# A change to a kernel

A Trainium2 kernel in Tile. Each change is traced through the code before it is run; then its result is given, and at the end why.

## The inputs

The reference program's inputs, by name, type and shape:

~~~text
x: float32 [32, 100, 128]
ctx_1024: float32 [32, 1444, 128]
mask_Bx1xSxS2_ik1: int32 [32, 1, 100, 1444]
mask_BxSxS2_ik1: int32 [32, 100, 1444]
mask_B_ik0: int32 [32]
g_xattn: float32 [4]
g_ffn: float32 [4]
L0_xattn_Wq: float32 [128, 128]
L0_xattn_bq: float32 [128]
L0_xattn_Wk: float32 [128, 128]
L0_xattn_bk: float32 [128]
L0_xattn_Wv: float32 [128, 128]
L0_xattn_bv: float32 [128]
L0_xattn_Wo: float32 [128, 128]
L0_xattn_bo: float32 [128]
L0_ffn_router_w: float32 [8, 128]
L0_ffn_rg: float32 [8, 128, 512]
L0_ffn_ru: float32 [8, 128, 512]
L0_ffn_rd: float32 [8, 512, 128]
L0_ffn_sg: float32 [128, 1024]
L0_ffn_su: float32 [128, 1024]
L0_ffn_sd: float32 [1024, 128]
L1_xattn_W_v: float32 [8, 8]
L1_xattn_W_o: float32 [128, 128]
L1_ffn_gw: float32 [128, 32]
L1_ffn_gb: float32 [32]
L1_ffn_w1: float32 [32, 128, 64]
L1_ffn_b1: float32 [32, 64]
L1_ffn_w3: float32 [32, 128, 64]
L1_ffn_b3: float32 [32, 64]
L1_ffn_w2: float32 [32, 64, 128]
L1_ffn_b2: float32 [32, 128]
L1_ffn_sw1: float32 [128, 128]
L1_ffn_sb1: float32 [128]
L1_ffn_sw3: float32 [128, 128]
L1_ffn_sb3: float32 [128]
L1_ffn_sw2: float32 [128, 128]
L1_ffn_sb2: float32 [128]
L2_xattn_Wq: float32 [128, 128]
L2_xattn_bq: float32 [128]
L2_xattn_Wk: float32 [128, 128]
L2_xattn_bk: float32 [128]
L2_xattn_Wv: float32 [128, 128]
L2_xattn_bv: float32 [128]
L2_xattn_ln_gamma: float32 [128]
L2_xattn_ln_beta: float32 [128]
L2_ffn_router_w: float32 [8, 128]
L2_ffn_gate_w: float32 [8, 352, 128]
L2_ffn_up_w: float32 [8, 352, 128]
L2_ffn_down_w: float32 [8, 128, 352]
L3_xattn_Wq: float32 [128, 128]
L3_xattn_Wk: float32 [128, 128]
L3_xattn_Wv: float32 [128, 128]
L3_xattn_Wo: float32 [128, 128]
L3_ffn_W_r: float32 [128, 128]
L3_ffn_W_k: float32 [128, 128]
L3_ffn_W_v: float32 [128, 128]
L3_ffn_mu_r: float32 [128]
L3_ffn_mu_k: float32 [128]
~~~

## The kernel

This version passes the check below. Parts that the changes do not touch are left out, as marked.

~~~python
from contextlib import ExitStack
import concourse.bass as bass
import concourse.tile as tile
from concourse import mybir
# ... lines 5 to 10 stand in the diff
PSUM = bass.MemoryType.PSUM
P = 128
B, S, D = 32, 100, 128
S2 = 1444
NQ = 4
QTR = S2 // NQ
# ... lines 17 to 23 stand in the diff
LN_EPS = 1e-5
F32_EPS = 1.1920928955078125e-07
NEG = -3.0e38
# ... lines 27 to 40 stand in the diff
    def __init__(self, tc, ctx, ins, out):
        self.tc, self.nc, self.ins, self.out = tc, tc.nc, ins, out
        nc = self.nc
        keep = ctx.enter_context(tc.tile_pool(name="keep", bufs=1))
        self.stat = ctx.enter_context(tc.tile_pool(name="stat", bufs=2))
        self.small = ctx.enter_context(tc.tile_pool(name="small", bufs=4))
        self.x = keep.tile([S, B, D], F32, name="x")
        nc.sync.dma_start(self.x, ins["x"].rearrange("b s d -> s b d"))
        self.cst = keep.tile([P, NCONST], F32, name="cst")
        nc.sync.dma_start(self.cst, ins["cst"])
        self.cols = keep.tile([P, NCOLS], F32, name="cols")
        nc.sync.dma_start(self.cols, ins["cols"])
        self.rows = keep.tile([P, NROWS], F32, name="rows")
        nc.sync.dma_start(self.rows, ins["rows"].partition_broadcast(P))
        lens = keep.tile([P, B], I32, name="lens")
        nc.sync.dma_start(lens, ins["lens"].partition_broadcast(P))
        self.lens = keep.tile([P, B], F32, name="lens_f")
        nc.vector.tensor_copy(self.lens, lens)
        self.tg = keep.tile([P, 8], F32, name="tg")
        nc.scalar.activation(self.tg, self.row("g_xattn", 8), AF.Tanh)
        self.ones = keep.tile([S, S], F32, name="ones")
        nc.vector.memset(self.ones, 1.0)
        self.mv = keep.tile([S, B, 2], F32, name="mv")
        self.ident = self.const("ident")
        for b in range(B):
            self.moments(b)
    def col(self, name, i=0):
        o, _ = COLS[name]
        return self.cols[:, o + i : o + i + 1]
    def row(self, name, n=None, p=P):
        o, w = ROWS[name]
        return self.rows[:p, o : o + (n or w)]
    def const(self, name, p=P):
        o, w = CONSTS[name]
        return self.cst[:p, o : o + w]
    def gate_x(self, layer):
        return self.tg[:S, layer : layer + 1]
    def gate_f(self, layer):
        return self.tg[:S, 4 + layer : 5 + layer]
    def load(self, pool, name, shape, src=None):
        t = pool.tile(shape, F32, name=f"w_{name}")
        self.nc.gpsimd.dma_start(t, self.ins[name] if src is None else src)
        return t
    def moments(self, b):
        st = self.small.tile([S, 6], F32, name="bnst")
        self.nc.vector.bn_stats(st, self.x[:, b, :])
        self.nc.vector.bn_aggr(self.mv[:, b, :], st)
    def inv_sqrt(self, var, eps, tag, scale=1.0):
        nc = self.nc
        v = self.stat.tile([S, B], F32, name=f"{tag}_v")
        nc.vector.tensor_scalar(v, var, scale, eps, ALU.mult, ALU.add)
        nc.scalar.activation(v, v, AF.Sqrt)
        r = self.stat.tile([S, B], F32, name=f"{tag}_r")
        nc.vector.reciprocal(r, v)
        return r
    def normed(self, b, rstd):
        xn = self.small.tile([S, D], F32, name="xn")
        self.nc.vector.tensor_scalar(
# ... lines 99 to 105 stand in the diff
            once, two, sp, ptp = pool("one", 1), pool("two", 2), pool("s", 8), pool("pt", 4)
            ps_s, ps_t = pool("pss", 4, space=PSUM), pool("pst", 2, space=PSUM)
            ps_v, ps_m = pool("psv", 1, space=PSUM), pool("psm", 1, space=PSUM)
            rstd = self.inv_sqrt(self.mv[:, :, 1], LN_EPS, "ln")
            gate = self.gate_x(layer)
# ... lines 111 to 148 stand in the diff
                xt = two.tile([P, S], F32, name="xt")
# ... lines 150 to 184 stand in the diff
                        nc.tensor.matmul(
                            pv[: KT[t], t - t0, :], ct[:, t * P : t * P + KT[t]], w["v"],
                            start=True, stop=True,
                        )
                    full = 4 if KT[t0 + 3] == P else 3
                    parts = [(P, t0, t0 + full)]
# ... lines 191 to 311 stand in the diff
                    evacuate(ex[:, :full, :], pt[:, :full, :])
                    if full < 4:
                        evacuate(ex[: KT[-1], 3, :], pt[: KT[-1], 3, :])
                    for t in range(t0, t0 + 4):
                        nc.tensor.matmul(
                            po, ex[: KT[t], t - t0, :], st["v"][: KT[t], t, :],
                            start=(t == 0), stop=(t == NT - 1),
                        )
                    yield
                dn = self.small.tile([S, 1], F32, name="dn1")
                nc.vector.scalar_tensor_tensor(
                    dn, st["neg"], 1e38, st["den"], ALU.is_lt, ALU.mult
                )
# ... lines 325 to 347 stand in the diff
        for b in range(B):
            st = self.small.tile([S, 6], F32, name="bnst")
            nc.vector.bn_stats(st, cx[:, b, :])
            nc.vector.bn_aggr(mv[:, b, :], st)
        rstd = self.inv_sqrt(mv[:, :, 1], LN_EPS, "cln")
        for b0 in range(0, B, GB):
            t = pool.tile([S, GB, D], F32, name="cn")
            for b in range(b0, b0 + GB):
                nc.vector.tensor_scalar(
                    t[:, b - b0, :], cx[:, b, :], mv[:, b, 0:1], rstd[:, b : b + 1], ALU.subtract, ALU.mult
                )
            spread = lambda r: r.unsqueeze(1).to_broadcast([S, GB, D])
            nc.gpsimd.tensor_tensor(t, t, spread(self.row("gamma", p=S)), ALU.mult)
            nc.gpsimd.tensor_tensor(t, t, spread(self.row("beta", p=S)), ALU.add)
            xs = self.x[:, b0 : b0 + GB, :]
            nc.vector.scalar_tensor_tensor(xs, t, gate, xs, ALU.mult, ALU.add)
            for b in range(b0, b0 + GB):
                self.moments(b)
    def ffn_pools(self, layer, es):
        pool = lambda n, k, **kw: es.enter_context(
            self.tc.tile_pool(name=f"f{layer}_{n}", bufs=k, **kw)
        )
        self.f1, self.f2, self.f3 = pool("one", 1), pool("two", 2), pool("three", 3)
        self.pg, self.pu = pool("pg", 2, space=PSUM), pool("pu", 2, space=PSUM)
        self.po, self.pm = pool("po", 2, space=PSUM), pool("pm", 2, space=PSUM)
    def misc(self):
        return self.pm.tile([P, 512], F32, name="misc", tag="m")
    def normed_t(self, squares=None):
        nc = self.nc
        rstd = self.inv_sqrt(self.mv[:, :, 1], LN_EPS, "ln")
        xt = self.f1.tile([P, B * S], F32, name="xt")
        for g in range(NG):
            ps = self.misc()
            for i in range(GB):
                b = g * GB + i
                xn = self.normed(b, rstd)
                nc.tensor.transpose(ps[:, i * S : (i + 1) * S], xn, self.ident[:S, :S])
                if squares is not None:
                    sq = self.small.tile([S, D], F32, name="sq")
# ... lines 387 to 389 left out
    def router(self, xt, wr, n):
# ... lines 391 to 393 left out
        for b0 in range(0, B, nb):
            ps = self.misc()
# ... lines 396 to 402 left out
    def spread(self, t, g, n):
# ... lines 404 to 416 left out
    def top_k(self, pool, s, g, n, k, tag):
# ... lines 418 to 421 left out
        for i in range(k):
# ... lines 423 to 432 left out
            if i < k - 1:
                flat = lambda t: t.rearrange("p g n -> p (g n)")
# ... lines 435 to 446 left out
        ps = self.misc()
# ... lines 448 to 451 left out
    def add_back(self, layer, g, ot, last=False):
        nc = self.nc
        ps = self.misc()
# ... lines 455 to 468 left out
        todo = None
# ... lines 470 to 494 left out
    def ffn0(self, w):
        nc = self.nc
        E, K, CAP = 8, 2, int(1.25 * B * S / 8)
# ... lines 498 to 513 left out
            cnt = self.f1.tile([S, B * E], F32, name="cnt")
# ... lines 515 to 555 left out
    def ffn1(self, w):
        nc = self.nc
        E, K, G, KG = 32, 4, 8, 4
        N = E // G
        with ExitStack() as es:
# ... lines 561 to 563 left out
            with self.tc.tile_pool(name="f1_route", bufs=1) as rp:
# ... lines 565 to 581 left out
            for g in range(NG):
                cols = slice(g * GT, (g + 1) * GT)
# ... lines 584 to 600 left out
    def ffn2(self, w):
        nc = self.nc
        E, CH = 8, [(0, 128), (128, 128), (256, 96)]
        with ExitStack() as es:
            self.ffn_pools(2, es)
            xt = self.normed_t()
            lg = self.router(xt, w["r"], E)
            wt = self.weights_t(self.top_k(self.f1, lg, B, E, 1, "t2"), E)
            for g in range(NG):
                xg = xt[:, g * GT : (g + 1) * GT]
                own = {}
                def unit(e, i, g=g, xg=xg, own=own):
# ... lines 613 to 617 left out
                    at, n = CH[i]
# ... lines 619 to 626 left out
    def ffn3(self, w):
        nc = self.nc
        with ExitStack() as es:
            self.ffn_pools(3, es)
            xt = self.normed_t()
            rest = self.f1.tile([P, 2], F32, name="rest")
            o = COLS["mu_r"][0]
            nc.vector.tensor_scalar(rest, self.cols[:, o : o + 2], -1.0, 1.0, ALU.mult, ALU.add)
            for g in range(NG):
# ... lines 636 to 638 left out
                for i, mu in enumerate(("mu_r", "mu_k")):
                    m = self.f2.tile([P, GB, S], F32, name=mu)
                    nc.gpsimd.memset(m[:, :, 0:1], 0.0)
                    nc.vector.tensor_scalar(
                        m[:, :, 1:], x3[:, :, : S - 1], rest[:, i : i + 1], None, ALU.mult
                    )
                    mf = m.rearrange("p b t -> p (b t)")
                    nc.vector.scalar_tensor_tensor(mf, xg, self.col(mu), mf, ALU.mult, ALU.add)
# ... lines 647 to 655 left out
                nc.vector.tensor_tensor(ka, ka, ka, ALU.mult)
                v = self.po.tile([P, GT], F32, name="out")
                nc.tensor.matmul(v, w["v"], ka, start=True, stop=True)
                ot = self.f2.tile([P, GT], F32, name="ot")
                nc.vector.tensor_tensor(ot, rs, v, ALU.mult)
                self.add_back(3, g, ot, last=True)
@with_exitstack
def tile_gated_cross_attention_stack(ctx: ExitStack, tc: tile.TileContext, ins: dict, out: bass.AP):
    m = Model(tc, ctx, ins, out)
    def weights(layer, attention, ffn):
# ... lines 666 to 673 stand in the diff
            "sel8": ("sel8", [8, 8, P], None),
            "sg": ("F0_sg", [P, 1024], None),
            "su": ("F0_su", [P, 1024], None),
            "sd": ("F0_sd", [P, 8, P], ins["F0_sd"].rearrange("(c p) h -> p c h", p=P)),
            "rg": ("F0_rg", [P, 8, 512], ins["F0_rg"].rearrange("e d i -> d e i")),
# ... lines 679 to 689 stand in the diff
            "w3": ("F1_w3", [P, 2048], None),
            "w2": ("F1_w2", [P, 16, P], None),
            "b2": ("F1_b2", [32, P], None),
            "sw1": ("F1_sw1", sq, None),
# ... lines 694 to 700 stand in the diff
            "r": ("F2_r", [P, 8], None),
            "sel8": ("sel8", [8, 8, P], None),
            "gate": ("F2_gate", [P, 8, 352], None),
# ... lines 704 to 724 stand in the diff
            o[h * DK : (h + 1) * DK, h * DK : (h + 1) * DK] = w.T
        return o
    a = {
        "x": i["x"],
        "ctxT": i["ctx_1024"].transpose(0, 2, 1),
        "mask1": i["mask_Bx1xSxS2_ik1"],
        "mask2": i["mask_BxSxS2_ik1"],
        "lens": i["mask_B_ik0"],
    }
# ... lines 734 to 751 stand in the diff
    a["F1_gw"] = i["L1_ffn_gw"]
    a["F1_w1"] = i["L1_ffn_w1"].transpose(1, 0, 2).reshape(D, 2048)
    a["F1_w3"] = i["L1_ffn_w3"].transpose(1, 0, 2).reshape(D, 2048)
    a["F1_w2"] = i["L1_ffn_w2"].reshape(16, P, D).transpose(1, 0, 2)
    a["F1_b2"] = i["L1_ffn_b2"]
    for n in ("sw1", "sw3", "sw2"):
        a[f"F1_{n}"] = i[f"L1_ffn_{n}"]
    a["F2_r"] = i["L2_ffn_router_w"].T
    a["F2_gate"] = i["L2_ffn_gate_w"].transpose(2, 0, 1)
    a["F2_up"] = i["L2_ffn_up_w"].transpose(2, 0, 1)
    down = np.zeros((8, 384, D), i["L2_ffn_down_w"].dtype)
    down[:, :352] = i["L2_ffn_down_w"].transpose(0, 2, 1)
    a["F2_down"] = down.reshape(8, 3, P, D).transpose(2, 0, 1, 3)
    for n in "rkv":
        a[f"F3_{n}"] = i[f"L3_ffn_W_{n}"].T
    cst = np.zeros((P, NCONST), np.float32)
    cst[:, 0:128] = np.eye(P)
    cst[:, 128:132] = (np.arange(P)[:, None] % 32) // DK == np.arange(NSET)
    cst[:S, 132:232] = np.triu(np.ones((S, S)))
    cst[:, 232:264] = np.arange(32, 0, -1)
    a["cst"] = cst
    a["sel8"] = np.repeat(np.eye(8, dtype=np.float32)[:, :, None], P, 2)
    a["sel32"] = np.repeat(np.eye(32, dtype=np.float32), 64, 1).reshape(32, 16, P)
    return {k: np.ascontiguousarray(v) for k, v in a.items()}
def kernel(**inputs):
# ... lines 777 to 780 left out
    ins = {
# ... lines 782 to 789 left out
~~~

## The check

Each version is built for the chip and then run in the instruction-level simulator with its race detector on. The run must end, and the outputs must be finite and agree with the reference within bounds. A version can fail by a data race, a semaphore race, a deadlock, NaN or inf, wrong values, a read of memory that it has not written, or a refusal by the build. The simulator fills memory that was never written with NaN and refuses most reads of bytes that still belong to an earlier tile. Tile gives a tile its slot at its first write; tiles of one tag take their slots in the order in which the code first writes them, while other ready work may be reordered; a deadlock over slots is found when the kernel is built.

## Change 1, to the kernel above

~~~diff
--- before.py
+++ after.py
@@ -5,6 +5,7 @@
 from concourse._compat import with_exitstack
 F32 = mybir.dt.float32
 I32 = mybir.dt.int32
+BF16 = mybir.dt.bfloat16
 AF = mybir.ActivationFunctionType
 ALU = mybir.AluOpType
 AX = mybir.AxisListType
@@ -17,7 +18,10 @@
 NT = -(-S2 // P)
 KT = [min(P, S2 - t * P) for t in range(NT)]
 NSET, NCG, DK = 4, 4, 8
-VPAD = D + 32 - DK
+VC = 32 + DK
+VW = NCG * VC + DK
+NCH = 3
+CH = [0, 482, 964, S2]
 GB = 4
 NG = B // GB
 GT = GB * S
@@ -27,14 +31,14 @@
 COLS = {
     "L0_bq": (0, 1), "L0_bk": (1, 1), "L2_bq": (2, 1), "L2_bk": (3, 1),
     "L1_sb1": (4, 1), "L1_sb3": (5, 1), "L1_sb2": (6, 1), "mu_r": (7, 1), "mu_k": (8, 1),
-    "L1_b1": (9, 16), "L1_b3": (25, 16),
+    "L1_b1": (9, 16), "L1_b3": (25, 16), "L0_bv": (41, 1),
 }
-NCOLS = 41
+NCOLS = 42
 ROWS = {
-    "L0_bv": (0, 128), "L0_bo": (128, 128), "L2_bv": (256, 128), "gamma": (384, 128),
-    "beta": (512, 128), "L1_gb": (640, 32), "g_xattn": (672, 4), "g_ffn": (676, 4),
+    "L0_bo": (0, 128), "L2_bv": (128, 128), "gamma": (256, 128), "beta": (384, 128), "L1_gb": (512, 32),
+    "g_xattn": (544, 4), "g_ffn": (548, 4),
 }
-NROWS = 680
+NROWS = 552
 CONSTS = {"ident": (0, 128), "qmask": (128, 4), "tri": (132, 100), "rev": (232, 32)}
 NCONST = 264
 class Model:
@@ -99,7 +103,314 @@
             xn, self.x[:, b, :], self.mv[:, b, 0:1], rstd[:, b : b + 1], ALU.subtract, ALU.mult
         )
         return xn
-    def attention(self, layer, w, scale, bq=None, bk=None, bv=None, bo=None, one_head=False):
+    def heads_attention(self, layer, w, scale, bq=None, bk=None, bv=None, bo=None):
+        nc, tc = self.nc, self.tc
+        E = mybir.EngineType
+        with ExitStack() as es:
+            pool = lambda n, k, **kw: es.enter_context(tc.tile_pool(name=f"a{layer}_{n}", bufs=k, **kw))
+            once, two, three, xp = pool("one", 1), pool("two", 2), pool("three", 3), pool("ex", 3)
+            ps, pvp = pool("ps", 7, space=PSUM), pool("pv", 1, space=PSUM)
+            bank = lambda n, dt=F32: ps.tile([P, 512 if dt == F32 else 1024], dt, name=n, tag="s")
+            rstd = self.inv_sqrt(self.mv[:, :, 1], LN_EPS, "ln")
+            gate = self.gate_x(layer)
+            qm = once.tile([P, NSET, S], F32, name="qm")
+            nc.vector.tensor_scalar(
+                qm, self.const("qmask").unsqueeze(2).to_broadcast([P, NSET, S]), scale, None, ALU.mult
+            )
+            oneb = once.tile([P, P], BF16, name="oneb")
+            nc.vector.memset(oneb, 1.0)
+            idb = once.tile([P, P], BF16, name="idb")
+            nc.vector.tensor_copy(idb, self.ident)
+            vts = [once.tile([P, NT, VW], F32, name=f"v{i}") for i in range(2)]
+            for v in vts:
+                nc.gpsimd.memset(v, 1.0)
+            mxs = [once.tile([S, NSET, P], BF16, name=f"mexp{i}") for i in range(2)]
+            for m in mxs:
+                nc.gpsimd.memset(m, 0.0)
+            if layer == 3:
+                iota = once.tile([P, S2], F32, name="iota")
+                nc.gpsimd.iota(
+                    iota, [[1, S2]], base=0, channel_multiplier=0, allow_small_or_imprecise_dtypes=True
+                )
+                key = once.tile([P, NT], F32, name="key")
+                nc.gpsimd.iota(
+                    key, [[P, NT]], base=0, channel_multiplier=1, allow_small_or_imprecise_dtypes=True
+                )
+            st = [{} for _ in range(B)]
+            def load(b):
+                t = st[b]
+                t["ct"] = three.tile([P, S2], F32, name="ct")
+                nc.sync.dma_start(t["ct"], self.ins["ctxT"][b])
+                t["ck"] = t["ct"]
+                if layer == 1:
+                    t["mi"] = two.tile([S, S2], I32, name="mi")
+                    nc.sync.dma_start(t["mi"], self.ins["mask1"][b, 0])
+                    t["mti"] = two.tile([P, NT * S], I32, name="mti")
+                    nc.sync.dma_start(t["mti"], self.ins["mask1T"][b])
+            def masks(b):
+                t = st[b]
+                if layer == 1:
+                    t["mask"] = two.tile([S, S2], F32, name="mask")
+                    t["cnt"] = self.small.tile([S, 1], F32, name="cnt")
+                    nc.vector.tensor_scalar(
+                        t["mask"], t["mi"], 0.0, 0.0, ALU.not_equal, ALU.add, accum_out=t["cnt"]
+                    )
+                    t["off"] = two.tile([P, NT * S], F32, name="off")
+                    nc.gpsimd.tensor_scalar(t["off"], t["mti"], 0.0, None, ALU.is_equal)
+                if layer == 3:
+                    ln = self.lens[:, b : b + 1]
+                    t["mask"] = two.tile([S, S2], F32, name="mask")
+                    nc.gpsimd.tensor_scalar(t["mask"], iota[:S], ln[:S], -1e6, ALU.is_ge, ALU.mult)
+                    t["ck"] = two.tile([P, S2], F32, name="ck")
+                    nc.gpsimd.tensor_scalar(t["ck"], iota, ln, None, ALU.is_lt)
+                    nc.gpsimd.tensor_tensor(t["ck"], t["ck"], t["ct"], ALU.mult)
+            def masks_by_key(b):
+                t = st[b]
+                if layer == 1:
+                    t["add"] = two.tile([P, NT * S], BF16, name="madd")
+                    nc.gpsimd.tensor_scalar(t["add"], t["off"], NEG, None, ALU.mult)
+                if layer == 3:
+                    t["kb"] = two.tile([P, NT], F32, name="kb")
+                    nc.gpsimd.tensor_scalar(t["kb"], key, self.lens[:, b : b + 1], -1e6, ALU.is_ge, ALU.mult)
+            def norm(b):
+                st[b]["xn"] = self.normed(b, rstd)
+            def q_in(b):
+                px = bank("px")
+                nc.tensor.transpose(px[:, :S], st[b]["xn"], self.ident[:S, :S])
+                st[b]["xt"] = two.tile([P, S], F32, name="xt")
+                nc.scalar.copy(st[b]["xt"], px[:, :S])
+            def q_out(b):
+                pq = bank("pq")
+                nc.tensor.matmul(pq[:, :S], w["q"], st[b]["xt"], start=True, stop=True)
+                st[b]["q"] = three.tile([P, NSET, S], F32, name="q")
+                spread = pq[:, :S].unsqueeze(1).to_broadcast([P, NSET, S])
+                if bq is None:
+                    nc.vector.tensor_tensor(st[b]["q"], spread, qm, ALU.mult)
+                else:
+                    nc.vector.scalar_tensor_tensor(st[b]["q"], spread, bq, qm, ALU.add, ALU.mult)
+            def k_part(b, i):
+                if i == 0:
+                    st[b]["k"] = three.tile([P, S2], F32, name="k")
+                at = slice(i * QTR, (i + 1) * QTR)
+                pk = bank("pk")
+                nc.tensor.matmul(pk[:, :QTR], w["k"], st[b]["ck"][:, at], start=True, stop=True)
+                if bk is None:
+                    nc.scalar.copy(st[b]["k"][:, at], pk[:, :QTR])
+                else:
+                    nc.scalar.activation(st[b]["k"][:, at], pk[:, :QTR], AF.Identity, bias=bk)
+            def v_part(b, i):
+                v = st[b]["v"] = vts[b % 2]
+                t0 = 4 * i
+                pv = bank("pv")
+                for t in range(t0, t0 + 4):
+                    nc.tensor.matmul(
+                        pv[: KT[t], (t - t0) * D : (t - t0 + 1) * D],
+                        st[b]["ct"][:, t * P : t * P + KT[t]], w["v"], start=True, stop=True,
+                    )
+                full = 4 if KT[t0 + 3] == P else 3
+                for kp, a, z in [(P, t0, t0 + full)] + ([(KT[-1], NT - 1, NT)] if full < 4 else []):
+                    dst = v[:kp, a:z, : NCG * VC].rearrange("p t (c e) -> p t c e", e=VC)[:, :, :, DK:]
+                    src = pv[:kp, (a - t0) * D : (z - t0) * D]
+                    nc.scalar.copy(dst, src.rearrange("p (t c e) -> p t c e", c=NCG, e=32))
+            def scores_max(b, j):
+                s, i = divmod(j, NCH)
+                t = st[b]
+                if j == 0:
+                    t["mx"] = two.tile([S, NSET * NCG, NCH], F32, name="mx")
+                a, z = CH[i], CH[i + 1]
+                pps = [bank("psc") for _ in range(NCG)]
+                for c in range(NCG):
+                    r = slice(32 * c, 32 * c + 32)
+                    nc.tensor.matmul(
+                        pps[c][:S, : z - a], t["q"][r, s, :], t["k"][r, a:z], start=True, stop=True
+                    )
+                for c in range(NCG):
+                    mx = t["mx"][:, s * NCG + c, i : i + 1]
+                    src = pps[c][:S, : z - a]
+                    if layer == 0:
+                        nc.vector.tensor_reduce(mx, src, AX.X, ALU.max)
+                    else:
+                        junk = two.tile([S, CH[1]], F32, name="junk")
+                        nc.vector.tensor_tensor_reduce(
+                            junk[:, : z - a], src, t["mask"][:, a:z], 1.0, -3.4e38,
+                            ALU.mult if layer == 1 else ALU.add, ALU.max, mx,
+                        )
+            def maxima(b):
+                t = st[b]
+                neg = t["neg"] = three.tile([S, NSET * NCG], F32, name="neg")
+                nc.vector.tensor_reduce(neg, t["mx"], AX.X, ALU.max, negate=True)
+                me = mxs[b % 2].rearrange("p s (c e) -> p s c e", e=32)
+                rest = neg.rearrange("p (s c) -> p s c", c=NCG)
+                for i in range(3):
+                    nc.gpsimd.tensor_copy(me[:, :, :, i], rest)
+                    if i < 2:
+                        less = self.small.tile([S, NSET, NCG], F32, name="less")
+                        nc.gpsimd.tensor_tensor(less, rest, me[:, :, :, i], ALU.subtract)
+                        rest = less
+            def maxima_t(b):
+                pm = bank("pm", BF16)
+                for s in range(NSET):
+                    nc.tensor.transpose(pm[:, s * S : (s + 1) * S], mxs[b % 2][:, s, :], idb[:S, :S])
+                st[b]["max"] = two.tile([P, NSET * S], BF16, name="maxt")
+                nc.scalar.copy(st[b]["max"], pm[:, : NSET * S])
+            def scores_exp(b, t):
+                s_, kp = st[b], KT[t]
+                pps = [bank("pse") for _ in range(NCG)]
+                for c in range(NCG):
+                    r = slice(32 * c, 32 * c + 32)
+                    nc.tensor.matmul(
+                        pps[c][:kp, : NSET * S], s_["k"][r, t * P : t * P + kp],
+                        s_["q"][r].rearrange("p s q -> p (s q)"), start=True, stop=False,
+                    )
+                for c in range(NCG):
+                    r = slice(32 * c, 32 * c + 32)
+                    nc.tensor.matmul(
+                        pps[c][:kp, : NSET * S], oneb[r, :kp], s_["max"][r], start=False, stop=layer != 1
+                    )
+                if layer == 1:
+                    for c in range(NCG):
+                        nc.tensor.matmul(
+                            pps[c][:kp, : NSET * S].rearrange("p (s q) -> p s q", s=NSET), idb[:kp, :kp],
+                            s_["add"][:kp, t * S : (t + 1) * S].unsqueeze(1).to_broadcast([kp, NSET, S]),
+                            start=False, stop=True,
+                        )
+                ex = s_["ex", t] = xp.tile([P, NCG, NSET * S], F32, name="ex")
+                for c in range(NCG):
+                    if layer == 3:
+                        nc.scalar.activation(
+                            ex[:kp, c], pps[c][:kp, : NSET * S], AF.Exp, bias=s_["kb"][:kp, t : t + 1]
+                        )
+                    else:
+                        nc.scalar.activation(ex[:kp, c], pps[c][:kp, : NSET * S], AF.Exp)
+            def values(b, t):
+                s_, kp = st[b], KT[t]
+                if t == 0:
+                    s_["out"] = pvp.tile([P, 512], F32, name="pav")
+                ex = s_.pop(("ex", t))
+                for c in range(NCG):
+                    o = VC * c
+                    nc.tensor.matmul(
+                        s_["out"][32 * c : 32 * c + 32, S : NSET * S], s_["v"][:kp, t, o + 16 : o + 48],
+                        ex[:kp, c, S:], start=t == 0, stop=t == NT - 1, skip_group_check=True,
+                    )
+                for c in range(NCG):
+                    o = VC * c
+                    nc.tensor.matmul(
+                        s_["out"][32 * c : 32 * c + 16, :S], s_["v"][:kp, t, o : o + 16],
+                        ex[:kp, c, :S], start=False, stop=t == NT - 1, skip_group_check=True,
+                    )
+            def off_values(b, i):
+                t = st[b]
+                if i == 0:
+                    t["po"] = bank("poff")
+                for k in range(4 * i, 4 * i + 4):
+                    nc.tensor.matmul(
+                        t["po"][:S, :D].rearrange("p (c e) -> p c e", e=32), t["off"][: KT[k], k * S : (k + 1) * S],
+                        t["v"][: KT[k], k, : NCG * VC].rearrange("p (c e) -> p c e", e=VC)[:, :, DK:],
+                        start=k == 0, stop=k == NT - 1,
+                    )
+                if i == 2:
+                    t["offv"] = two.tile([S, D], F32, name="offv")
+                    nc.scalar.copy(t["offv"], t["po"][:S, :D])
+                    t["noff"] = self.small.tile([S, 1], F32, name="noff")
+                    nc.vector.tensor_scalar(t["noff"], t["cnt"], -1.0, float(S2), ALU.mult, ALU.add)
+                    t["woff"] = two.tile([S, NSET * NCG], F32, name="woff")
+                    nc.vector.tensor_scalar(t["woff"], t["neg"], 0.0, None, ALU.min)
+                    nc.scalar.activation(t["woff"], t["woff"], AF.Exp)
+            def end_copy(b):
+                st[b]["oc"] = two.tile([P, NSET * S], F32, name="oc")
+                nc.scalar.copy(st[b]["oc"], st[b]["out"][:, : NSET * S])
+            def end_turn(b):
+                t = st[b]
+                pt = bank("pt")
+                for i, s in enumerate((1, 2, 3, 0)):
+                    nc.tensor.transpose(
+                        pt[:S, i * P : (i + 1) * P], t["oc"][:, s * S : (s + 1) * S], self.ident
+                    )
+                rd = self.small.tile([S, NSET, NCG], F32, name="rd")
+                o = t["o"] = two.tile([S, D], F32, name="o")
+                o4 = o.rearrange("p (c s e) -> p s c e", c=NCG, s=NSET)
+                sums = pt[:S, :384].rearrange("p (s c e) -> p s c e", s=3, e=32)[:, :, :, 24]
+                sum0 = pt[:S, 384:].rearrange("p (c e) -> p c e", e=32)
+                parts = pt[:S, :408].rearrange("p (s e) -> p s e", e=136)[:, :, :P].rearrange(
+                    "p s (c e) -> p s c e", e=32)[:, :, :, :DK]
+                if layer == 1:
+                    wo = t["woff"].rearrange("p (s c) -> p s c", c=NCG)
+                    d = self.small.tile([S, NSET, NCG], F32, name="dsum")
+                    nc.vector.scalar_tensor_tensor(d[:, 1:], wo[:, 1:], t["noff"], sums, ALU.mult, ALU.add)
+                    nc.vector.scalar_tensor_tensor(d[:, 0], wo[:, 0], t["noff"], sum0[:, :, 0], ALU.mult, ALU.add)
+                    nc.vector.reciprocal(rd, d)
+                    f = two.tile([S, D], F32, name="of")
+                    f4 = f.rearrange("p (c s e) -> p s c e", c=NCG, s=NSET)
+                    v4 = t["offv"].rearrange("p (c s e) -> p s c e", c=NCG, s=NSET)
+                    nc.vector.tensor_tensor(f4, v4, wo.unsqueeze(3).to_broadcast([S, NSET, NCG, DK]), ALU.mult)
+                    nc.vector.tensor_tensor(f4[:, 1:], f4[:, 1:], parts, ALU.add)
+                    nc.vector.tensor_tensor(f4[:, 0], f4[:, 0], sum0[:, :, DK : 2 * DK], ALU.add)
+                    nc.vector.tensor_tensor(o4, f4, rd.unsqueeze(3).to_broadcast([S, NSET, NCG, DK]), ALU.mult)
+                else:
+                    nc.vector.reciprocal(rd[:, 1:], sums)
+                    nc.vector.reciprocal(rd[:, 0], sum0[:, :, 0])
+                    nc.vector.tensor_tensor(
+                        o4[:, 1:], parts, rd[:, 1:].unsqueeze(3).to_broadcast([S, 3, NCG, DK]), ALU.mult
+                    )
+                    nc.vector.tensor_tensor(
+                        o4[:, 0], sum0[:, :, DK : 2 * DK], rd[:, 0].unsqueeze(2).to_broadcast([S, NCG, DK]), ALU.mult
+                    )
+            def end_back(b):
+                pa = bank("pa")
+                nc.tensor.transpose(pa[:, :S], st[b]["o"], self.ident[:S, :S])
+                at = st[b]["at"] = two.tile([P, S], F32, name="at")
+                if bv is None:
+                    nc.scalar.copy(at, pa[:, :S])
+                else:
+                    nc.scalar.activation(at, pa[:, :S], AF.Identity, bias=bv)
+            def end_out(b):
+                po = bank("po")
+                nc.tensor.matmul(po[:S, :D], st[b]["at"], w["o"], start=True, stop=True)
+                add = po[:S, :D]
+                if bo is not None:
+                    add = self.small.tile([S, D], F32, name="pob")
+                    nc.vector.tensor_tensor(add, po[:S, :D], bo[:S], ALU.add)
+                nc.vector.scalar_tensor_tensor(
+                    self.x[:, b, :], add, gate, self.x[:, b, :], ALU.mult, ALU.add
+                )
+                self.moments(b)
+                st[b] = None
+            plan = [(-14, load), (-11, masks), (-8, norm), (NT - 2, masks_by_key)]
+            tail = [(-7, q_in), (-6, q_out)]
+            tail += [(i - 5, lambda b, i=i: k_part(b, i)) for i in range(NQ)]
+            tail += [(2 + 3 * i, lambda b, i=i: v_part(b, i)) for i in range(3)]
+            tail += [(NT + 1, maxima_t)]
+            if layer == 1:
+                tail += [(NT - 2 + i, lambda b, i=i: off_values(b, i)) for i in range(3)]
+            lag = NT + 2
+            end = lag + NT
+            tail += [(end + 1, end_turn), (end + 2, end_back), (end + 3, end_out)]
+            with tc.manual_schedule(engines={E.PE, E.DVE, E.Activation, E.Pool, E.SP}):
+                for g in range(-14, NT * (B - 1) + end + 4):
+                    def at(step):
+                        b, r = divmod(g - step, NT)
+                        return b if r == 0 and 0 <= b < B else None
+                    for step, f in plan:
+                        if (b := at(step)) is not None:
+                            f(b)
+                    b, t = divmod(g - lag, NT)
+                    if 0 <= b < B:
+                        scores_exp(b, t)
+                    b, j = divmod(g, NT)
+                    if 0 <= b < B:
+                        scores_max(b, j)
+                        if j == NT - 1:
+                            maxima(b)
+                    b, t = divmod(g - lag - 1, NT)
+                    if 0 <= b < B:
+                        values(b, t)
+                        if t == NT - 1:
+                            end_copy(b)
+                    for step, f in tail:
+                        if (b := at(step)) is not None:
+                            f(b)
+    def attention(self, layer, w, scale, bq, bk, bv):
         nc, tc = self.nc, self.tc
         with ExitStack() as es:
             pool = lambda n, k, **kw: es.enter_context(tc.tile_pool(name=f"a{layer}_{n}", bufs=k, **kw))
@@ -111,38 +422,19 @@
             rot = [0]
             def evacuate(dst, src):
                 rot[0] = (rot[0] + 1) % 7
-                if layer == 1 or rot[0] < 4:
+                if rot[0] < 4:
                     nc.scalar.copy(dst, src)
                 else:
                     nc.vector.tensor_copy(dst, src)
-            if one_head:
-                cx = once.tile([S, B, D], F32, name="cx")
-            else:
-                qm = once.tile([P, NSET], F32, name="qm")
-                nc.vector.tensor_scalar(qm, self.const("qmask"), scale, None, ALU.mult)
-            if layer == 3:
-                iota = once.tile([P, S2], F32, name="iota")
-                nc.gpsimd.iota(
-                    iota, [[1, S2]], base=0, channel_multiplier=0, allow_small_or_imprecise_dtypes=True
-                )
+            cx = once.tile([S, B, D], F32, name="cx")
             def prologue(b):
                 ct = two.tile([P, S2], F32, name="ct")
                 nc.sync.dma_start(ct, self.ins["ctxT"][b])
                 st = {}
-                if layer in (1, 2):
-                    mi = two.tile([S, S2], I32, name="mi")
-                    src = self.ins["mask1"][b, 0] if layer == 1 else self.ins["mask2"][b]
-                    nc.sync.dma_start(mi, src)
-                    st["mask"] = two.tile([S, S2], F32, name="mask")
-                    if layer == 1:
-                        nc.vector.tensor_scalar(st["mask"], mi, 0, None, ALU.not_equal)
-                    else:
-                        nc.vector.tensor_scalar(st["mask"], mi, 0, NEG, ALU.is_equal, ALU.mult)
-                if layer == 3:
-                    st["mask"] = two.tile([S, S2], F32, name="mask")
-                    nc.vector.tensor_scalar(
-                        st["mask"], iota[:S], self.lens[:S, b : b + 1], -1e6, ALU.is_ge, ALU.mult
-                    )
+                mi = two.tile([S, S2], I32, name="mi")
+                nc.sync.dma_start(mi, self.ins["mask2"][b])
+                st["mask"] = two.tile([S, S2], F32, name="mask")
+                nc.vector.tensor_scalar(st["mask"], mi, 0, NEG, ALU.is_equal, ALU.mult)
                 xn = self.normed(b, rstd)
                 px = ps_m.tile([P, S], F32, name="px", tag="m")
                 nc.tensor.transpose(px, xn, self.ident[:S, :S])
@@ -150,35 +442,15 @@
                 nc.scalar.copy(xt, px)
                 pq = ps_m.tile([P, S], F32, name="pq", tag="m")
                 nc.tensor.matmul(pq, w["q"], xt, start=True, stop=True)
-                if one_head:
-                    st["q"] = two.tile([P, S], F32, name="q")
-                    nc.vector.tensor_scalar(st["q"], pq, bq, scale, ALU.add, ALU.mult)
-                else:
-                    st["q"] = two.tile([P, NSET, S], F32, name="q")
-                    for s in range(NSET):
-                        m = qm[:, s : s + 1]
-                        if bq is None:
-                            nc.vector.tensor_scalar(st["q"][:, s, :], pq, m, None, ALU.mult)
-                        else:
-                            nc.vector.tensor_scalar(st["q"][:, s, :], pq, bq, m, ALU.add, ALU.mult)
+                st["q"] = two.tile([P, S], F32, name="q")
+                nc.vector.tensor_scalar(st["q"], pq, bq, scale, ALU.add, ALU.mult)
                 st["k"] = two.tile([P, S2], F32, name="k")
                 for i in range(NQ):
                     at = slice(i * QTR, (i + 1) * QTR)
                     pk = ps_s.tile([P, QTR], F32, name="pk", tag="s")
                     nc.tensor.matmul(pk, w["k"], ct[:, at], start=True, stop=True)
-                    kd = st["k"][:, at]
-                    if layer == 3:
-                        nc.vector.scalar_tensor_tensor(
-                            kd, iota[:, at], self.lens[:, b : b + 1], pk, ALU.is_lt, ALU.mult
-                        )
-                    elif bk is None:
-                        nc.scalar.copy(kd, pk)
-                    else:
-                        nc.scalar.activation(kd, pk, AF.Identity, bias=bk)
-                width = D if one_head else VPAD
-                st["v"] = two.tile([P, NT, width], F32, name="v")
-                if not one_head:
-                    nc.gpsimd.memset(st["v"][:, :, D:], 0.0)
+                    nc.scalar.activation(st["k"][:, at], pk, AF.Identity, bias=bk)
+                st["v"] = two.tile([P, NT, D], F32, name="v")
                 for t0 in range(0, NT, 4):
                     pv = ps_s.tile([P, 4, D], F32, name="pv", tag="s")
                     for t in range(t0, t0 + 4):
@@ -191,121 +463,33 @@
                     if full < 4:
                         parts.append((KT[-1], NT - 1, NT))
                     for kp, a, z in parts:
-                        dst, src = st["v"][:kp, a:z, :D], pv[:kp, a - t0 : z - t0, :]
-                        if bv is None:
-                            nc.scalar.copy(dst, src)
-                        else:
-                            nc.vector.tensor_tensor(
-                                dst, src, bv[:kp].unsqueeze(1).to_broadcast([kp, z - a, D]), ALU.add
-                            )
+                        nc.vector.tensor_tensor(
+                            st["v"][:kp, a:z, :], pv[:kp, a - t0 : z - t0, :],
+                            bv[:kp].unsqueeze(1).to_broadcast([kp, z - a, D]), ALU.add,
+                        )
                 return st
-            def masked(st, dst, src, i, mx):
-                mask = st["mask"][:, i * QTR : (i + 1) * QTR] if layer else None
-                if layer == 0:
-                    nc.vector.tensor_scalar(dst, src, 1.0, None, ALU.mult, ALU.max, accum_out=mx)
-                elif layer == 1:
-                    nc.vector.scalar_tensor_tensor(dst, src, 1e-20 * scale, mask, ALU.add, ALU.mult)
-                else:
-                    nc.vector.tensor_tensor_reduce(dst, src, mask, 1.0, -3.4e38, ALU.add, ALU.max, mx)
-            def phase_a(st, s):
-                if s == 0:
-                    st["den"] = two.tile([S, NSET * NCG], F32, name="den")
-                nm = 1 if layer == 1 else NQ
-                mx = self.small.tile([S, NCG, nm], F32, name="mx")
-                scs = st["sc"] = [sp.tile([S, S2], F32, name="sc") for _ in range(NCG)]
-                for i in range(NQ):
-                    at = slice(i * QTR, (i + 1) * QTR)
-                    pps = [ps_s.tile([S, QTR], F32, name="psc", tag="s") for _ in range(NCG)]
-                    for c in range(NCG):
-                        r = slice(32 * c, 32 * c + 32)
-                        nc.tensor.matmul(pps[c], st["q"][r, s, :], st["k"][r, at], start=True, stop=True)
-                    for c in range(NCG):
-                        masked(st, scs[c][:, at], pps[c], i, mx[:, c, i : i + 1] if nm > 1 else None)
-                    yield
-                if layer == 1:
-                    for c in range(NCG):
-                        nc.vector.tensor_reduce(mx[:, c, :], scs[c], AX.X, ALU.max)
-                neg = self.small.tile([S, NCG], F32, name="neg")
-                nc.vector.tensor_reduce(neg, mx, AX.X, ALU.max, negate=True)
-                for c in range(NCG):
-                    i = s * NCG + c
-                    nc.scalar.activation(
-                        scs[c], scs[c], AF.Exp, bias=neg[:, c : c + 1], accum_out=st["den"][:, i : i + 1]
-                    )
-            def phase_b(b, st, s, scs):
-                if s == 0:
-                    st["pv"] = ps_v.tile([P, NSET, S], F32, name="pav")
-                def values(t, ex):
-                    for c in range(NCG):
-                        h8 = DK * (4 * c + s)
-                        nc.tensor.matmul(
-                            st["pv"][32 * c : 32 * c + 32, s, :],
-                            st["v"][: KT[t], t, h8 : h8 + 32],
-                            ex[: KT[t], c, :],
-                            start=(t == 0),
-                            stop=(t == NT - 1),
-                        )
-                todo = None
-                for t in range(NT):
-                    kp = KT[t]
-                    pt = ps_t.tile([P, NCG, S], F32, name="ptp", tag="t")
-                    for c in range(NCG):
-                        nc.tensor.transpose(pt[:kp, c, :], scs[c][:, t * P : t * P + kp], self.ident[:S, :S])
-                    ex = ptp.tile([P, NCG, S], F32, name="ex")
-                    evacuate(ex[:kp], pt[:kp])
-                    if todo is not None:
-                        values(*todo)
-                    todo = (t, ex)
-                    if t % 3 == 2:
-                        yield
-                values(*todo)
-                if s == NSET - 1:
-                    project(b, st)
-            def project(b, st):
-                rd = self.small.tile([S, NSET * NCG], F32, name="rd")
-                nc.vector.reciprocal(rd, st["den"])
-                re = two.tile([S, NSET * NCG, 32], F32, name="re")
-                nc.vector.tensor_copy(re, rd.unsqueeze(2).to_broadcast([S, NSET * NCG, 32]))
-                ref = re.rearrange("p a c -> p (a c)")
-                pt = ps_t.tile([P, NSET, S], F32, name="ptn", tag="t")
-                for k in range(NSET):
-                    nc.tensor.transpose(pt[:, k, :], ref[:, k * P : (k + 1) * P], self.ident[:S, :S])
-                rn = two.tile([P, NSET, S], F32, name="rn")
-                nc.scalar.copy(rn, pt)
-                at = two.tile([P, NSET, S], F32, name="at")
-                nc.vector.tensor_tensor(at, st["pv"], rn, ALU.mult)
-                po = ps_m.tile([S, D], F32, name="po", tag="m")
-                for k in range(NSET):
-                    nc.tensor.matmul(po, at[:, k, :], w["o"][:, k, :], start=(k == 0), stop=(k == NSET - 1))
-                add = po
-                if bo is not None:
-                    add = self.small.tile([S, D], F32, name="pob")
-                    nc.vector.tensor_tensor(add, po, bo[:S], ALU.add)
-                nc.vector.scalar_tensor_tensor(
-                    self.x[:, b, :], add, gate, self.x[:, b, :], ALU.mult, ALU.add
-                )
-                self.moments(b)
-            def one_a(st, s):
+            def scores(st):
                 st["den"] = two.tile([S, 1], F32, name="den")
                 mx = self.small.tile([S, NQ], F32, name="mx1")
-                sc = sp.tile([S, S2], F32, name="sc")
-                st["sc"] = [sc]
+                sc = st["sc"] = sp.tile([S, S2], F32, name="sc")
                 for i in range(NQ):
                     at = slice(i * QTR, (i + 1) * QTR)
                     pp = ps_s.tile([S, QTR], F32, name="psc", tag="s")
                     nc.tensor.matmul(pp, st["q"], st["k"][:, at], start=True, stop=True)
-                    masked(st, sc[:, at], pp, i, mx[:, i : i + 1])
+                    nc.vector.tensor_tensor_reduce(
+                        sc[:, at], pp, st["mask"][:, at], 1.0, -3.4e38, ALU.add, ALU.max, mx[:, i : i + 1]
+                    )
                     yield
                 st["neg"] = self.small.tile([S, 1], F32, name="neg1")
                 nc.vector.tensor_reduce(st["neg"], mx, AX.X, ALU.max, negate=True)
                 nc.scalar.activation(sc, sc, AF.Exp, bias=st["neg"], accum_out=st["den"])
-            def one_b(b, st, s, scs):
+            def values(b, st):
                 po = ps_v.tile([S, D], F32, name="poc")
                 for t0 in range(0, NT, 4):
                     pt = ps_t.tile([P, 4, S], F32, name="ptp", tag="t")
                     for t in range(t0, t0 + 4):
                         nc.tensor.transpose(
-                            pt[: KT[t], t - t0, :], scs[0][:, t * P : t * P + KT[t]], self.ident[:S, :S]
+                            pt[: KT[t], t - t0, :], st["sc"][:, t * P : t * P + KT[t]], self.ident[:S, :S]
                         )
                     ex = ptp.tile([P, 4, S], F32, name="ex")
                     full = 4 if KT[t0 + 3] == P else 3
@@ -325,23 +509,19 @@
                 rd = self.small.tile([S, 1], F32, name="rd1")
                 nc.vector.reciprocal(rd, dn)
                 nc.vector.tensor_scalar(cx[:, b, :], po, rd, None, ALU.mult)
-            nset = 1 if one_head else NSET
-            run_a, run_b = (one_a, one_b) if one_head else (phase_a, phase_b)
             state = {0: prologue(0)}
             behind = iter(())
             for b in range(B):
-                for s in range(nset):
-                    if s == nset - 1 and b + 1 < B:
-                        state[b + 1] = prologue(b + 1)
-                    for _ in run_a(state[b], s):
-                        next(behind, None)
-                    for _ in behind:
-                        pass
-                    behind = run_b(b, state[b], s, state[b]["sc"])
+                if b + 1 < B:
+                    state[b + 1] = prologue(b + 1)
+                for _ in scores(state[b]):
+                    next(behind, None)
+                for _ in behind:
+                    pass
+                behind = values(b, state[b])
             for _ in behind:
                 pass
-            if one_head:
-                self.context_norm(cx, gate, two)
+            self.context_norm(cx, gate, two)
     def context_norm(self, cx, gate, pool):
         nc = self.nc
         mv = pool.tile([S, B, 2], F32, name="cmv")
@@ -666,8 +846,8 @@
         wp = ctx2.enter_context(tc.tile_pool(name=f"w{layer}", bufs=1))
         att = {k: m.load(wp, f"A{layer}_{k}", s) for k, s in attention.items()}
         return att, {k: m.load(wp, n, s, src) for k, (n, s, src) in ffn.items()}
-    sq, so = [P, P], [P, NSET, D]
-    heads = {"q": sq, "k": sq, "v": sq, "o": so}
+    sq = [P, P]
+    heads = {"q": sq, "k": sq, "v": sq, "o": sq}
     with ExitStack() as ctx2:
         a, f = weights(0, heads, {
             "r": ("F0_r", [P, 8], None),
@@ -679,11 +859,11 @@
             "ru": ("F0_ru", [P, 8, 512], ins["F0_ru"].rearrange("e d i -> d e i")),
             "rd": ("F0_rd", [P, 8, 4, P], ins["F0_rd"].rearrange("e (c p) h -> p e c h", p=P)),
         })
-        m.attention(0, a, DK ** -0.5, bq=m.col("L0_bq"), bk=m.col("L0_bk"), bv=m.row("L0_bv"),
-                    bo=m.row("L0_bo"))
+        m.heads_attention(0, a, DK ** -0.5, bq=m.col("L0_bq"), bk=m.col("L0_bk"), bv=m.col("L0_bv"),
+                          bo=m.row("L0_bo"))
         m.ffn0(f)
     with ExitStack() as ctx2:
-        a, f = weights(1, {"q": sq, "o": so}, {
+        a, f = weights(1, {"q": sq, "o": sq}, {
             "gw": ("F1_gw", [P, 32], None),
             "sel32": ("sel32", [32, 16, P], None),
             "w1": ("F1_w1", [P, 2048], None),
@@ -694,7 +874,7 @@
             "sw3": ("F1_sw3", sq, None),
             "sw2": ("F1_sw2", sq, None),
         })
-        m.attention(1, {**a, "k": a["q"], "v": a["q"]}, D ** -0.5)
+        m.heads_attention(1, {**a, "k": a["q"], "v": a["q"]}, D ** -0.5)
         m.ffn1(f)
     with ExitStack() as ctx2:
         a, f = weights(2, {"q": sq, "k": sq, "v": sq}, {
@@ -704,21 +884,16 @@
             "up": ("F2_up", [P, 8, 352], None),
             "down": ("F2_down", [P, 8, 3, P], None),
         })
-        m.attention(2, a, D ** -0.5, bq=m.col("L2_bq"), bk=m.col("L2_bk"), bv=m.row("L2_bv"),
-                    one_head=True)
+        m.attention(2, a, D ** -0.5, bq=m.col("L2_bq"), bk=m.col("L2_bk"), bv=m.row("L2_bv"))
         m.ffn2(f)
     with ExitStack() as ctx2:
         a, f = weights(3, heads, {k: (f"F3_{k}", sq, None) for k in "rkv"})
-        m.attention(3, a, DK ** -0.5)
+        m.heads_attention(3, a, DK ** -0.5)
         m.ffn3(f)
 def layout(i):
     import numpy as np
     i = {k: np.asarray(v) for k, v in i.items()}
     flat = lambda *names: np.concatenate([i[n].reshape(-1) for n in names])
-    def out_rows(wo):
-        w = np.zeros((NCG, 32, NSET, D), wo.dtype)
-        w[:, :DK] = wo.reshape(NCG, NSET, DK, D).transpose(0, 2, 1, 3)
-        return w.reshape(P, NSET, D)
     def blocks(w):
         o = np.zeros((D, D), w.dtype)
         for h in range(D // DK):
@@ -734,18 +909,21 @@
     cols = [i[n].reshape(1, -1) for n in (
         "L0_xattn_bq", "L0_xattn_bk", "L2_xattn_bq", "L2_xattn_bk", "L1_ffn_sb1", "L1_ffn_sb3", "L1_ffn_sb2",
         "L3_ffn_mu_r", "L3_ffn_mu_k")]
-    cols += [i["L1_ffn_b1"].reshape(16, P), i["L1_ffn_b3"].reshape(16, P)]
+    cols += [i["L1_ffn_b1"].reshape(16, P), i["L1_ffn_b3"].reshape(16, P), i["L0_xattn_bv"].reshape(1, P)]
+    by_key = np.zeros((B, NT * P, S), i["mask_Bx1xSxS2_ik1"].dtype)
+    by_key[:, :S2] = a["mask1"][:, 0].transpose(0, 2, 1)
+    a["mask1T"] = by_key.reshape(B, NT, P, S).transpose(0, 2, 1, 3).reshape(B, P, NT * S)
     a["cols"] = np.concatenate(cols).T
-    a["rows"] = flat("L0_xattn_bv", "L0_xattn_bo", "L2_xattn_bv", "L2_xattn_ln_gamma", "L2_xattn_ln_beta",
+    a["rows"] = flat("L0_xattn_bo", "L2_xattn_bv", "L2_xattn_ln_gamma", "L2_xattn_ln_beta",
                      "L1_ffn_gb", "g_xattn", "g_ffn")
     for n in "qkv":
         a[f"A0_{n}"] = i[f"L0_xattn_W{n}"].T
         a[f"A2_{n}"] = i[f"L2_xattn_W{n}"]
         a[f"A3_{n}"] = i[f"L3_xattn_W{n}"]
     a["A1_q"] = blocks(i["L1_xattn_W_v"])
-    a["A0_o"] = out_rows(i["L0_xattn_Wo"].T)
-    a["A1_o"] = out_rows(i["L1_xattn_W_o"].T)
-    a["A3_o"] = out_rows(i["L3_xattn_Wo"])
+    a["A0_o"] = i["L0_xattn_Wo"].T
+    a["A1_o"] = i["L1_xattn_W_o"].T
+    a["A3_o"] = i["L3_xattn_Wo"]
     a["F0_r"] = i["L0_ffn_router_w"].T
     for n in ("sg", "su", "sd", "rg", "ru", "rd"):
         a[f"F0_{n}"] = i[f"L0_ffn_{n}"]
~~~

### Trace

1. Hunks in order.
- Constants: adds `BF16`, `VC = 40`, `VW = 168`, `NCH = 3`, `CH = [0, 482, 964, 1444]`. `L0_bv` moves from `ROWS` to column 41 of `COLS`.
- New `heads_attention` for layers 0, 1, 3: pools `one`(1), `two`(2), `three`(3), `ex`(3), PSUM `ps` (7 slots, tag "s") and `pv` (1 slot, `pav`). A software pipeline is issued under `manual_schedule` on PE, DVE, Activation, Pool, SP.
- `attention` is cut to the one-head path of layer 2. It has no explicit waits, so none go with the removed blocks.
- Callers: `o` weights become [128, 128], `bv` a column. `layout` adds `mask1T` [32, 128, 1200] and drops `out_rows`.

2. Constants. NT = 12, KT[11] = 1444 − 1408 = 36. NSET × NCH = 12 matches j in 0..11. `rows`: 4 × 128 + 32 + 4 + 4 = 552. `cols`: 9 + 16 + 16 + 1 = 42. PSUM: 7 + 1 = 8 banks; the bf16 `pm` is 1024 × 2 = 2048 bytes, one bank. Every count agrees with its constant.

3. Schedule for item b, offsets from g = 12b: load −14, masks −11, norm −8, q_in −7, q_out −6, k_part −5..−2, scores_max 0..11, v_part 2, 5, 8, masks_by_key 10, off_values 10..12, maxima 11, maxima_t 13, scores_exp 14..25, values 15..26, end_copy 26, end_turn 27, end_back 28, end_out 29.

4. Do the SBUF slots free in time?
- `q`, `k` (3 slots): written from −6, last read 25; item b+3 writes at 30 and 31.
- `neg`: 11 to 12. `max`: 13 to 25, b+2 at 37. `mask`: −11 to 11, b+2 at 13. `off`: −11 to 12, b+2 at 13. `madd`, `kb`: 10 to 25, b+2 at 34. `ck`: −11 to −2. `ex`: one step, 3 slots.
- `cnt` (4 slots): −11 to 12. `noff`, `woff`, `offv`: 12 to 27, b+2 at 36.
- `vts[b % 2]`: last read by `values` at 26; `v_part(b+2, 0)` runs at 24 + 2 = 26 in `tail`, after `values(b, 11)` in the same step. The old values are read first.
- `pav`: `end_copy(b)` at 26, `values(b+1, 0)` at 27.
No slot is claimed ahead of its release.

5. Does tag "s" deadlock? A steady step takes 4 `pse`, 4 `psc` and a few tail banks from 7 slots. Each is read within the function that allocates it, except `poff`, which is held from 10 to 12 while about 16 further banks are taken. At step 11 `pse` takes 4 with `poff` live, and `psc` takes the 2 free slots, then waits on the Exp reads of `pse`, which are already issued. Slots come from a free pool, so 6 circulate and no cycle forms in the printed order. How `manual_schedule` assigns slots is not printed; a strict rotation would meet `poff`, and that stays a possibility only.

6. Row tiles. The matmuls `s_["k"][r, ...]` for c = 0..3 write separate tiles `pps[c]`. In layer 1 the third matmul uses `idb[:kp, :kp]`, over the full array except at t = 11 (kp = 36), into the bank that row tile c wrote just before. The Trainium skill, page "PSUM — Partial Sum Buffer", states the collision for different row tiles of one tiling mode and that matmuls complete in program order. Here the modes differ, so a collision is not shown, and the suspicion stays weak. The group mixes fp32 and bf16 matmuls, each with matching operands.

7. `values` accumulation in `pav`. At t = 0 the first loop writes quadrant c, columns 100..399, `start=True`; per the same page this clears the bits of the bank in that quadrant. The second loop writes partitions 32c..32c+15, columns 0..99, `start=False`: bits are clear, so it overwrites at t = 0 and adds for t = 1..11. This is the working idiom of disjoint columns with one first matmul.

8. What does that leave unwritten? `s_["out"][32 * c : 32 * c + 16, :S]` covers 16 of 32 partitions. Partitions 16..31, 48..63, 80..95, 112..127, columns 0..99 of `pav` get no write in any trip, and no memset touches `pav`. `end_copy` then runs `nc.scalar.copy(st[b]["oc"], st[b]["out"][:, : NSET * S])`, all 128 partitions, columns 0..399. At g = 26, b = 0, layer 0, it reads 64 partitions × 100 columns that this tile never wrote. For b = 0 these bytes are NaN-filled fresh memory: layer 0 attention is the first PSUM user in the printed code. For b = 1, at g = 38, the new `pav` tile reads those bytes in a slot the earlier tile held, still without a write of its own.

9. Would the garbage reach a result if the read were let through? `end_turn` transposes `oc[:, 0:100]` into `pt[:S, 384:512]`; the unwritten partitions become columns 16..31 of each 32-group. `sum0[:, :, 0]` and `sum0[:, :, 8:16]` skip them. The outputs need not be spoiled, so the fault is the read itself: unwritten PSUM enters `oc`, then passes through a PE transpose with NaN in the data operand.

10. Value layout. Each `v` group holds 8 ones, then 32 values; columns 160..167 are ones. The window `o+16 : o+48` gives rows 0..7 = set 1, 8..15 = set 2, 16..23 = set 3, 24..31 = ones (c = 3 ends at 168 = VW). `parts` uses stride 136, so set i+1 starts 8i further in; the last index is 272 + 96 + 7 = 375, below 384. `sums` reads row 24. Window `o : o+16` gives ones then set 0, matching `sum0`. The indices hold.

11. Maxima and masks. `me[..., 0..2]` hold the three bf16 parts of −max, the rest zero from the memset; the ones matmul sums 32 rows to −max. Layer 1: unmasked keys enter the max as 0, so `neg` ≤ 0 whenever a key is off; `woff`, `noff` and `offv` restore those terms, and −3e38 fits bf16. `bv` after normalisation is exact since weights sum to 1. The dropped 1e-20 term is negligible.

12. Operands. Each VectorE instruction in `end_turn` takes one PSUM tensor; GpSimd touches SBUF only. `pm` is a bf16 transpose with runs of 100 at even offsets. The `ins` dictionary that must carry `mask1T` is in lines left out.

13. Forecast. The one fault certain on every schedule is step 8: `end_copy` reads `pav` partitions 32c+16..32c+31, columns 0..99, which nothing writes. It is expected to be reported as a read of unwritten or stale memory in layer 0; NaN on the way is the second reading. A slot deadlock over `poff` or a refusal would come earlier, at build, but neither follows from the printed lines.

Verdict before the run: it reads memory that it has not written, or goes out of bounds (chance of passing: 17 in 100).

### Result

The version read memory that it had not written, or went out of bounds.

~~~text
RuntimeError: Attempt to read data for psum tensor pav_564 (id: 90) accessed memory that's partially uninitialized
~~~

## Trying a fix

Step 8 found this: the message's `pav_564`, "partially uninitialized", is the `pav` tile that `end_copy` reads whole, with partitions 32c+16..32c+31 of columns 0..99 unwritten. The repair must write them; widening the `:S` matmul to 32 rows also leaves `oc` whole for `end_turn`.

~~~diff
--- before.py
+++ after.py
@@ -297,5 +297,5 @@
                     o = VC * c
                     nc.tensor.matmul(
-                        s_["out"][32 * c : 32 * c + 16, :S], s_["v"][:kp, t, o : o + 16],
+                        s_["out"][32 * c : 32 * c + 32, :S], s_["v"][:kp, t, o : o + 32],
                         ex[:kp, c, :S], start=False, stop=t == NT - 1, skip_group_check=True,
                     )
~~~

The `:S` matmul now covers all 32 partitions of each quadrant, so the two loops fill columns 0..399 of `pav`. The added rows use finite values of sets 1 and 2, which `sum0` never picks; the last window ends at 152, below `VW`, and no slot is added. Layers 1 and 3 were not reached before this error, so the mixed row tiles of layer 1 or a numerical slip may still show. Chance of passing: 77 in 100.

The patched version passed the check.

The run bears the cause out, and the patch cures it: the read rows are now written by TensorE instead of being skipped. It gives up the narrow 16-row window and takes no order or overlap away. "`end_copy` reads whole" is false: `pav` has 512 columns and the copy takes columns 0..399. "The repair must write them" is too strict: a copy that leaves those rows out, with the same rows of `oc` written in another way, would also keep to the rule. The run covers layers 1 and 3 too; the patched version was not run on a chip.

## Why change 1 failed

The rule, given by the check and its message: each element that a copy such as `end_copy`'s reads must have been written first. Before the change, `h8 : h8 + 32` filled all 32 rows for each set, the zeros beyond `D` padding the last three windows.

Harm on a chip is unsettled. By the Trainium skill, page "PSUM — Partial Sum Buffer", PSUM keeps earlier data; stale values land in unread columns, unless a stale NaN spreads through the transpose.

The trace in hindsight. Step 8 decided the case and holds. Two steps are loosely worded: in step 11 the keys that enter the max as 0 are those whose mask is 0, and in step 12 the VectorE instructions of `end_turn` take at most one PSUM tensor, since `nc.vector.reciprocal(rd, d)` takes none. Step 5 rested on unprinted `manual_schedule` behaviour and step 12 on the left-out `ins` lines; the version was built and ran, so the `poff` deadlock and a refusal are both ruled out. The patched version leaves the row-tile lines of step 6 and the flags of step 7 alone and passes the simulator; on a chip they are not run. Step 9's question, whether the stale bytes could spoil a result, stays open for the version before the patch.

To carry over. When several matmuls fill different partition and column ranges of one PSUM tile and a single copy evacuates it, compare the copy's full rectangle with the union of all writes to that tile, including rows that later code discards.
